# A change to a kernel

A Trainium2 kernel in raw Bass. Each change is traced through the code before it is run; then its result is given, and at the end why.

## The inputs

From the reference program:

~~~python
kernel_name = 'mk_dlrm_tower_d1_rec_r8_f8fbd5'
~~~

The reference program's inputs, by name, type and shape:

~~~text
r_dense_x: float32 [512, 128]
ids: int32 [512, 26]
tbl_0: float32 [1000, 128]
tbl_1: float32 [1250, 128]
tbl_2: float32 [12500, 128]
tbl_3: float32 [125000, 128]
tbl_4: float32 [1250, 128]
tbl_5: float32 [1000, 128]
tbl_6: float32 [1250, 128]
tbl_7: float32 [1250, 128]
tbl_8: float32 [1000, 128]
tbl_9: float32 [12500, 128]
tbl_10: float32 [1250, 128]
tbl_11: float32 [12500, 128]
tbl_12: float32 [1000, 128]
tbl_13: float32 [12500, 128]
tbl_14: float32 [12500, 128]
tbl_15: float32 [1000, 128]
tbl_16: float32 [12500, 128]
tbl_17: float32 [12500, 128]
tbl_18: float32 [12500, 128]
tbl_19: float32 [1000, 128]
tbl_20: float32 [1250, 128]
tbl_21: float32 [1000, 128]
tbl_22: float32 [1250, 128]
tbl_23: float32 [1250, 128]
tbl_24: float32 [1000, 128]
tbl_25: float32 [1250, 128]
W_top1: float32 [479, 512]
b_top1: float32 [512]
W_top2: float32 [512, 256]
b_top2: float32 [256]
W_top3: float32 [256, 1]
~~~

## The kernel

This version passes the check below.

~~~python
from contextlib import ExitStack
import concourse.bass as bass
from concourse import mybir
F32 = mybir.dt.float32
BF16 = mybir.dt.bfloat16
F16 = mybir.dt.float16
I32 = mybir.dt.int32
ALU = mybir.AluOpType
ACT = mybir.ActivationFunctionType
P = 128
B, D = 512, 128
FIELDS = 26
VECS = FIELDS + 1
QUAD = 32
TILES = B // P
PICKED = [0, 5, 8, 12, 15]
SMALL = 1000
ROWS_EACH = 8
SP_ROWS = SMALL // ROWS_EACH
PARTS = 3
GATHERED = [f for f in range(FIELDS) if f not in PICKED]
K = len(PICKED)
ORDER = PICKED + [FIELDS] + GATHERED
AHEAD = K + 1
BLOCKS = [list(range(k, min(k + 4, VECS))) for k in range(AHEAD, VECS, 4)]
NB = len(BLOCKS)
LOW = NB // 2
FIELD_CUT = ORDER[BLOCKS[LOW][0]]
FIRST = ([("lookup", 0), ("block", 0), ("block", 1), ("lookup", 1), ("block", 2), ("lookup", 2), ("block", 3),
          ("lookup", 3), ("block", 4)] + [("block", k) for k in range(5, NB)] + [("lookup", k) for k in range(4, K)])
GROUP = P // QUAD
GROUPS = P // GROUP
STEPS = (VECS + GROUP - 1) // GROUP
COLS = STEPS * GROUP
SPARE = QUAD - VECS
XROWS = GROUP * SPARE * STEPS
FILL = 8
FILLS = GROUPS // FILL
TP = 3
N1, N2 = 512, 256
C1, C2 = N1 // P, N2 // P
def build(nc, x_t, ids, picked_ids, picked_tables, tables, w1, b1, w2, b2, w3, out):
    ids_v = ids.rearrange("(p t) f -> p t f", t=TILES)
    with ExitStack() as ctx:
        def sb(name, shape, dt=F32):
            return ctx.enter_context(nc.sbuf_tensor(name, shape, dt))
        def pb(name, shape):
            return ctx.enter_context(nc.psum_tensor(name, shape, F32))
        def sem(name):
            return ctx.enter_context(nc.semaphore(name))
        row_no = sb("row_no", [P, ROWS_EACH])
        ids_all = sb("ids_all", [P, 2, B], I32)
        ids_f = sb("ids_f", [P, 2, B], F16)
        hot = sb("hot", [P, 2, ROWS_EACH, B], BF16)
        tbl = sb("tbl", [P, 2, ROWS_EACH, D])
        rest = sb("rest", [P, 2, ROWS_EACH, D])
        part = sb("part", [P, 2, PARTS, ROWS_EACH, D], BF16)
        found = sb("found", [D, AHEAD, B])
        ident = sb("ident", [P, P])
        idx = sb("idx", [P, FIELDS], I32)
        rows = sb("rows", [P, VECS - AHEAD, D])
        xt = sb("xt", [D, P, QUAD])
        zt = sb("zt", [P, STEPS, P])
        w1_sb = sb("w1_sb", [P, STEPS, N1])
        w2_sb = sb("w2_sb", [P, C1, N2])
        w3_sb = sb("w3_sb", [P, C2])
        b1_sb = sb("b1_sb", [P, C1])
        b2_sb = sb("b2_sb", [P, C2])
        h1 = sb("h1", [P, C1, P])
        h2 = sb("h2", [P, C2, P])
        y_sb = sb("y_sb", [P, TILES])
        tp = pb("tp", [P, TP, 4, P])
        gram = pb("gram", [P, 2, FILL, P])
        ps2 = pb("ps2", [P, 4, P])
        def lookup_bank(k):
            return gram[:, k % 2, 0:4, :].rearrange("d a b -> d (a b)")
        def chunk(c):
            return gram[:, c // 2, 4 * (c % 2), :]
        s_sp = sem("sp_cleared")
        s_pool = sem("pool_cleared")
        s_zero = sem("ident_zeroed")
        s_ident = sem("ident_ready")
        s_no = sem("row_no_ready")
        s_pad = sem("pads_zeroed")
        s_ids = [sem(f"picked_ids_in_{i}") for i in range(2)]
        s_tbl = [sem(f"picked_table_in_{i}") for i in range(2)]
        s_idf = sem("ids_converted")
        s_hi = sem("part_0_ready")
        s_rest = sem("rest_ready")
        s_mid = sem("part_1_ready")
        s_lo = sem("part_2_ready")
        s_hot = sem("one_hot_ready")
        s_look = sem("looked_up")
        s_found = sem("found_copied")
        s_idx = [sem("idx_low_in"), sem("idx_high_in")]
        s_dense = sem("dense_in")
        s_spare = sem("spare_rows_in")
        s_rows = [sem(f"rows_in_{k}") for k in range(NB)]
        s_w1 = sem("w1_in")
        s_w2 = sem("w2_in")
        s_tr = [sem(f"transposed_{k}") for k in range(NB)]
        s_xt = sem("xt_blocks_ready")
        s_xp = sem("xt_picked_ready")
        s_gram = sem("gram_ready")
        s_za = sem("z_copied_act")
        s_zv = sem("z_copied_dve")
        s_l1 = sem("layer1_ready")
        s_h1 = sem("h1_ready")
        s_l2 = sem("layer2_ready")
        s_h2 = sem("h2_ready")
        s_l3 = sem("layer3_ready")
        s_y = sem("y_ready")
        s_out = sem("out_written")
        block = ctx.enter_context(nc.Block())
        gathers = [16 * len(blk) for blk in BLOCKS]
        def z_copies(copy, f, samples, done):
            b0 = GROUP * FILL * f
            for s in samples:
                for q in range(GROUP):
                    last = copy(
                        zt[QUAD * q:QUAD * q + VECS, :, b0 + s:b0 + GROUP * FILL:GROUP].rearrange("p j g -> p g j"),
                        gram[QUAD * s:QUAD * s + VECS, f % 2, :, s * COLS + q:(s + 1) * COLS:GROUP])
            last.then_inc(done, 1)
        @block.sync
        def _(sp):
            def low_ids(t):
                sp.dma_start(idx[:, 0:FIELD_CUT], ids_v[:, bass.ds(t, 1), 0:FIELD_CUT]).then_inc(s_idx[0], 16)
            def high_ids(t):
                sp.dma_start(idx[:, FIELD_CUT:], ids_v[:, bass.ds(t, 1), FIELD_CUT:]).then_inc(s_idx[1], 16)
            def spare_rows(t):
                for q in range(GROUP):
                    n = SPARE * STEPS
                    sp.dma_start(zt[QUAD * q + VECS:QUAD * (q + 1), :, :],
                                 x_t[n * q:n * (q + 1), bass.ds(t, 1), :].rearrange("(i j) t b -> i (j t) b", j=STEPS)
                                 ).then_inc(s_spare, 16)
            low_ids(0)
            high_ids(0)
            for k in range(K):
                if k >= 2:
                    sp.wait_ge(s_idf, k - 1)
                sp.dma_start(ids_all[:, k % 2, :],
                             picked_ids[k:k + 1, :].to_broadcast([P, B])).then_inc(s_ids[k % 2], 16)
                if k >= 2:
                    sp.wait_ge(s_rest, k - 1)
                sp.dma_start(tbl[0:SP_ROWS, k % 2],
                             picked_tables[k].rearrange("(p c) d -> p c d", c=ROWS_EACH)).then_inc(s_tbl[k % 2], 16)
            sp.dma_start(found[:, K, :], x_t[0:D].rearrange("d t b -> d (t b)")).then_inc(s_dense, 16)
            sp.dma_start(w1_sb[:, :, :], w1).then_inc(s_w1, 16)
            spare_rows(0)
            sp.dma_start(w2_sb[:, :, :], w2.rearrange("(c p) n -> p c n", p=P)).then_inc(s_w2, 16)
            sp.dma_start(w3_sb[:, :], w3).then_inc(s_w2, 16)
            sp.dma_start(b1_sb[:, :], b1).then_inc(s_w2, 16)
            sp.dma_start(b2_sb[:, :], b2).then_inc(s_w2, 16)
            with sp.Fori(1, TILES) as t:
                for k in range(LOW):
                    sp.wait_ge(s_tr[k], t + 1)
                sp.sem_inc(s_sp, 1)
                low_ids(t)
                for k in range(LOW, NB):
                    sp.wait_ge(s_tr[k], t + 1)
                sp.sem_inc(s_sp, 1)
                high_ids(t)
                sp.wait_ge(s_l1, C1 * t)
                sp.sem_inc(s_sp, 1)
                spare_rows(t)
            sp.wait_ge(s_y, TILES + 1)
            sp.dma_start(out.rearrange("(p t) o -> p (t o)", t=TILES), y_sb[:, :]).then_inc(s_out, 16)
            sp.wait_ge(s_out, 16)
        @block.gpsimd
        def _(pool):
            pool.iota(row_no[:, :], [[1, ROWS_EACH]], base=0, channel_multiplier=ROWS_EACH,
                      allow_small_or_imprecise_dtypes=True).then_inc(s_no, 1)
            pool.memset(ident[:, :], 0.0).then_inc(s_zero, 1)
            pool.wait_ge(s_zero, 1)
            pool.affine_select(out=ident[:, :], in_=ident[:, :], compare_op=ALU.not_equal, fill=1.0,
                               base=0, pattern=[[-1, P]], channel_multiplier=1).then_inc(s_ident, 1)
            with pool.Fori(0, TILES) as t:
                for k, blk in enumerate(BLOCKS):
                    if k in (0, LOW):
                        pool.wait_ge(s_idx[k // LOW], 16 * t + 16)
                        for m in (range(LOW) if k == 0 else range(LOW, NB)):
                            pool.wait_ge(s_tr[m], t + 1)
                        pool.sem_inc(s_pool, 1)
                    for p in blk:
                        f = ORDER[p]
                        pool.indirect_dma_start(
                            rows[:, p - AHEAD, :], None, tables[f][:, :],
                            bass.IndirectOffsetOnAxis(ap=idx[:, f:f + 1], axis=0),
                        ).then_inc(s_rows[k], 16)
        @block.scalar
        def _(act):
            def copy(dst, src):
                return act.activation(dst, src, ACT.Copy)
            def convert_ids(k):
                i = k % 2
                act.wait_ge(s_ids[i], 16 * (k // 2 + 1))
                if k >= 2:
                    act.wait_ge(s_hot, k - 1)
                copy(ids_f[:, i, :], ids_all[:, i, :]).then_inc(s_idf, 1)
            def part0(k):
                i = k % 2
                act.wait_ge(s_tbl[i], 16 * (k // 2 + 1))
                if k >= 2:
                    act.wait_ge(s_look, k - 1)
                copy(part[0:SP_ROWS, i, 0], tbl[0:SP_ROWS, i]).then_inc(s_hi, 1)
            def part1(k):
                act.wait_ge(s_rest, k + 1)
                copy(part[0:SP_ROWS, k % 2, 1], rest[0:SP_ROWS, k % 2]).then_inc(s_mid, 1)
            act.sem_inc(s_h1, 1)
            act.sem_inc(s_y, 1)
            for k in range(2):
                convert_ids(k)
                part0(k)
            part1(0)
            for k in range(K):
                if k + 1 < K:
                    part1(k + 1)
                if k + 2 < K:
                    convert_ids(k + 2)
                act.wait_ge(s_look, k + 1)
                copy(found[:, k, :], lookup_bank(k)).then_inc(s_found, 1)
                if k + 2 < K:
                    part0(k + 2)
            act.wait_ge(s_found, K)
            act.wait_ge(s_dense, 16)
            act.wait_ge(s_w2, 64)
            def tile(t, follows):
                if follows:
                    act.wait_ge(s_gram, FILLS * t)
                copy(xt[:, :, 0:AHEAD].rearrange("d b k -> d k b"),
                     found[:, :, bass.ds(t * P, P)]).then_inc(s_xp, 1)
                if follows:
                    act.wait_ge(s_l1, C1 * t)
                for f in range(FILLS):
                    act.wait_ge(s_gram, FILLS * t + (f + 1))
                    z_copies(copy, f, (0, 1), s_za)
                for c in range(C1):
                    act.wait_ge(s_l1, C1 * t + (c + 1))
                    act.activation(h1[:, c, :], chunk(c), ACT.Relu, bias=b1_sb[:, c:c + 1]).then_inc(s_h1, 1)
                act.wait_ge(s_l2, t + 1)
                for c in range(C2):
                    act.activation(h2[:, c, :], ps2[:, c, :], ACT.Relu, bias=b2_sb[:, c:c + 1]).then_inc(s_h2, 1)
                act.wait_ge(s_l3, t + 1)
                copy(y_sb[:, bass.ds(t, 1)], ps2[:, C2, 0:1]).then_inc(s_y, 1)
            tile(0, False)
            with act.Fori(1, TILES) as t:
                tile(t, True)
        @block.vector
        def _(dve):
            dve.memset(xt[:, :, VECS:QUAD], 0.0).then_inc(s_pad, 1)
            dve.wait_ge(s_no, 1)
            def one_hot(k):
                dve.wait_ge(s_idf, k + 1)
                if k >= 2:
                    dve.wait_ge(s_look, k - 1)
                for c in range(ROWS_EACH):
                    last = dve.tensor_scalar(hot[0:SP_ROWS, k % 2, c, :], ids_f[0:SP_ROWS, k % 2, :],
                                             row_no[0:SP_ROWS, c:c + 1], None, ALU.is_equal)
                last.then_inc(s_hot, 1)
            def left(k, n, before, done):
                whole, to = ((tbl, rest), (rest, part[:, :, PARTS - 1]))[n]
                dve.wait_ge(before, k + 1)
                dve.tensor_tensor(to[0:SP_ROWS, k % 2], whole[0:SP_ROWS, k % 2], part[0:SP_ROWS, k % 2, n],
                                  ALU.subtract).then_inc(done, 1)
            def xt_block(t, k):
                blk = BLOCKS[k]
                dve.wait_ge(s_tr[k], t + 2)
                dve.tensor_copy(xt[:, :, blk[0]:blk[-1] + 1],
                                tp[:, k % TP, 0:len(blk), :].rearrange("d f b -> d b f")).then_inc(s_xt, 1)
            def z_fills(t):
                for f in range(FILLS):
                    dve.wait_ge(s_gram, FILLS * t + (f + 1))
                    z_copies(dve.tensor_copy, f, (2, 3), s_zv)
            def tile(t):
                dve.wait_ge(s_gram, FILLS * t)
                for k in range(NB):
                    xt_block(t, k)
                dve.wait_ge(s_l1, C1 * t)
                z_fills(t)
            one_hot(0)
            left(0, 0, s_hi, s_rest)
            for what, k in FIRST:
                if what == "block":
                    xt_block(0, k)
                    continue
                if k + 1 < K:
                    one_hot(k + 1)
                left(k, 1, s_mid, s_lo)
                if k + 1 < K:
                    left(k + 1, 0, s_hi, s_rest)
            z_fills(0)
            with dve.Fori(1, TILES) as t:
                tile(t)
        @block.tensor
        def _(pe):
            for k in range(NB):
                pe.sem_inc(s_tr[k], 1)
            def lookup(k):
                i = k % 2
                pe.wait_ge(s_hot, k + 1)
                if k >= 2:
                    pe.wait_ge(s_found, k - 1)
                for n, ready in enumerate((s_hi, s_mid, s_lo)):
                    pe.wait_ge(ready, k + 1)
                    for c in range(ROWS_EACH):
                        last = pe.matmul(lookup_bank(k), part[0:SP_ROWS, i, n, c, :], hot[0:SP_ROWS, i, c, :],
                                         start=n == 0 and c == 0, stop=n == PARTS - 1 and c == ROWS_EACH - 1)
                last.then_inc(s_look, 1)
            def transposes(t, k, follows):
                pe.wait_ge(s_rows[k], gathers[k] * t + gathers[k])
                if k >= TP:
                    pe.wait_ge(s_xt, NB * t + (k - TP + 1))
                elif follows:
                    pe.wait_ge(s_xt, NB * t)
                for i, p in enumerate(BLOCKS[k]):
                    last = pe.transpose(tp[:, k % TP, i, :], rows[:, p - AHEAD, :], ident[:, :])
                last.then_inc(s_tr[k], 1)
            def products(t, f):
                if f >= 2:
                    for done in (s_za, s_zv):
                        pe.wait_ge(done, FILLS * t + (f - 1))
                else:
                    pe.wait_ge(s_h1, C1 * t + 1)
                for g in range(FILL):
                    b0 = (f * FILL + g) * GROUP
                    last = pe.matmul(
                        gram[:, f % 2, g, 0:GROUP * COLS].rearrange("p (s v) -> p s v", s=GROUP),
                        xt[:, b0:b0 + GROUP, :].rearrange("d s v -> d (s v)"),
                        xt[:, b0:b0 + GROUP, 0:COLS], start=True, stop=True)
                last.then_inc(s_gram, 1)
            def layer1(c):
                for j in range(STEPS):
                    last = pe.matmul(chunk(c), w1_sb[:, j, c * P:(c + 1) * P], zt[:, j, :],
                                     start=j == 0, stop=j == STEPS - 1)
                last.then_inc(s_l1, 1)
            def layer2(t, j):
                pe.wait_ge(s_h1, C1 * t + (j + 2))
                for c in range(C2):
                    last = pe.matmul(ps2[:, c, :], w2_sb[:, j, c * P:(c + 1) * P], h1[:, j, :],
                                     start=j == 0 and c == 0, stop=j == C1 - 1, skip_group_check=True)
                if j == C1 - 1:
                    last.then_inc(s_l2, 1)
            def layer3(t):
                pe.wait_ge(s_h2, C2 * t + C2)
                for c in range(C2):
                    last = pe.matmul(ps2[:, C2, 0:1], h2[:, c, :], w3_sb[:, c:c + 1],
                                     start=c == 0, stop=c == C2 - 1)
                last.then_inc(s_l3, 1)
            def all_products(t):
                pe.wait_ge(s_xt, NB * t + NB)
                pe.wait_ge(s_xp, t + 1)
                for f in range(FILLS):
                    products(t, f)
            def layers(t):
                pe.wait_ge(s_spare, 16 * GROUP * t + 16 * GROUP)
                for done in (s_za, s_zv):
                    pe.wait_ge(done, FILLS * t + FILLS)
                layer1(0)
                layer1(1)
                pe.wait_ge(s_y, t + 1)
                for j in range(2, C1):
                    layer2(t, j - 2)
                    layer1(j)
                layer2(t, C1 - 2)
            for what, k in FIRST:
                if what == "lookup":
                    lookup(k)
                else:
                    if k == 0:
                        pe.wait_ge(s_ident, 1)
                    transposes(0, k, False)
            pe.wait_ge(s_pad, 1)
            pe.wait_ge(s_w1, 16)
            pe.wait_ge(s_w2, 64)
            with pe.Fori(0, TILES - 1) as t:
                all_products(t)
                transposes(t + 1, 0, True)
                layers(t)
                transposes(t + 1, 1, True)
                layer2(t, C1 - 1)
                transposes(t + 1, 2, True)
                layer3(t)
                for k in range(3, NB):
                    transposes(t + 1, k, True)
            all_products(TILES - 1)
            layers(TILES - 1)
            layer2(TILES - 1, C1 - 1)
            layer3(TILES - 1)
def pair_rows():
    row = {}
    for i in range(VECS):
        for j in range(i + 1, VECS):
            row[i, j] = len(row)
    pairs = len(row)
    nothing = pairs + D
    out = [[nothing] * STEPS for _ in range(P)]
    for q in range(GROUP):
        for r in range(QUAD):
            for j in range(STEPS):
                b = GROUP * j + q
                if r >= VECS:
                    out[QUAD * q + r][j] = pairs + min((q * SPARE + r - VECS) * STEPS + j, D)
                elif r < b < VECS:
                    out[QUAD * q + r][j] = row[min(ORDER[r], ORDER[b]), max(ORDER[r], ORDER[b])]
    return out
def kernel(**inputs):
    import numpy as np
    import concourse.bacc as bacc
    from concourse.bass_utils import run_bass_kernel_spmd as run
    nc = bacc.Bacc("TRN2", target_bir_lowering=False, num_devices=1)
    arrays = {}
    def give(name, a):
        arrays[name] = np.ascontiguousarray(a)
        return nc.dram_tensor(name, a.shape, mybir.dt.from_np(arrays[name].dtype), kind="ExternalInput").ap()
    w1 = np.asarray(inputs["W_top1"])
    padded = np.concatenate([w1, np.zeros((1, N1), w1.dtype)])
    ids, x = np.asarray(inputs["ids"]), np.asarray(inputs["r_dense_x"])
    args = [
        give("x_t", np.concatenate([x, np.zeros((B, XROWS - D), x.dtype)], 1).reshape(P, TILES, XROWS).transpose(2, 1, 0)),
        give("ids", ids),
        give("picked_ids", ids.reshape(P, TILES, FIELDS)[:, :, PICKED].transpose(2, 1, 0).reshape(K, B)),
        give("picked_tables", np.stack([np.asarray(inputs[f"tbl_{f}"]) for f in PICKED])),
        {f: give(f"tbl_{f}", inputs[f"tbl_{f}"]) for f in GATHERED},
        give("w1", padded[np.array(pair_rows())]),
        give("b1", np.asarray(inputs["b_top1"]).reshape(C1, P).T),
        give("w2", inputs["W_top2"]),
        give("b2", np.asarray(inputs["b_top2"]).reshape(C2, P).T),
        give("w3", np.asarray(inputs["W_top3"]).reshape(C2, P).T),
    ]
    out = nc.dram_tensor("y", (B, 1), F32, kind="ExternalOutput").ap()
    build(nc, *args, out)
    return run(nc, [arrays], core_ids=[0]).results[0]["y"]
~~~

## The check

Each version is built for the chip and then run in the instruction-level simulator with its race detector on. The run must end, and the outputs must be finite and agree with the reference within bounds. A version can fail by a data race, a semaphore race, a deadlock, NaN or inf, wrong values, a read of memory that it has not written, or a refusal by the build. The simulator fills memory that was never written with NaN and refuses most reads of bytes that still belong to an earlier tile. The race detector takes semaphore waits and drains, with what follows from them, as order. Queue order serves between TensorE's matmuls and transposes, except in the row-tile case below; on another engine it does not order a compute instruction's write after an earlier compute instruction's read, whatever the distance. It also counts as data races, when nothing orders them, two engines on one PSUM bank and 32-partition quadrant, reads included; two matmuls from different row tiles of one tiling mode into one bank and quadrant; and two Pool instructions in which different Q7 cores both read or both write the same 16 partitions, the cores being counted from each operand's start partition. A wait on an engine's compute instruction covers its earlier compute instructions. Most reads of SBUF or PSUM bytes last written under another tensor's name are refused, padding included.

## Change 1, to the kernel above

~~~diff
--- before.py
+++ after.py
@@ -121,6 +121,11 @@
                         zt[QUAD * q:QUAD * q + VECS, :, b0 + s:b0 + GROUP * FILL:GROUP].rearrange("p j g -> p g j"),
                         gram[QUAD * s:QUAD * s + VECS, f % 2, :, s * COLS + q:(s + 1) * COLS:GROUP])
             last.then_inc(done, 1)
+        def picked_loads(eng, k):
+            eng.dma_start(ids_all[:, k % 2, :],
+                          picked_ids[k:k + 1, :].to_broadcast([P, B])).then_inc(s_ids[k % 2], 16)
+            eng.dma_start(tbl[0:SP_ROWS, k % 2],
+                          picked_tables[k].rearrange("(p c) d -> p c d", c=ROWS_EACH)).then_inc(s_tbl[k % 2], 16)
         @block.sync
         def _(sp):
             def low_ids(t):
@@ -135,15 +140,8 @@
                                  ).then_inc(s_spare, 16)
             low_ids(0)
             high_ids(0)
-            for k in range(K):
-                if k >= 2:
-                    sp.wait_ge(s_idf, k - 1)
-                sp.dma_start(ids_all[:, k % 2, :],
-                             picked_ids[k:k + 1, :].to_broadcast([P, B])).then_inc(s_ids[k % 2], 16)
-                if k >= 2:
-                    sp.wait_ge(s_rest, k - 1)
-                sp.dma_start(tbl[0:SP_ROWS, k % 2],
-                             picked_tables[k].rearrange("(p c) d -> p c d", c=ROWS_EACH)).then_inc(s_tbl[k % 2], 16)
+            for k in range(2):
+                picked_loads(sp, k)
             sp.dma_start(found[:, K, :], x_t[0:D].rearrange("d t b -> d (t b)")).then_inc(s_dense, 16)
             sp.dma_start(w1_sb[:, :, :], w1).then_inc(s_w1, 16)
             spare_rows(0)
@@ -206,8 +204,9 @@
             def part1(k):
                 act.wait_ge(s_rest, k + 1)
                 copy(part[0:SP_ROWS, k % 2, 1], rest[0:SP_ROWS, k % 2]).then_inc(s_mid, 1)
-            act.sem_inc(s_h1, 1)
-            act.sem_inc(s_y, 1)
+                if k + 2 < K:
+                    act.wait_ge(s_idf, k + 1)
+                    picked_loads(act, k + 2)
             for k in range(2):
                 convert_ids(k)
                 part0(k)
@@ -351,17 +350,27 @@
                 pe.wait_ge(s_xp, t + 1)
                 for f in range(FILLS):
                     products(t, f)
-            def layers(t):
+            def layers(t, following):
+                steps = iter(following)
+                next(steps, None)
+                next(steps, None)
                 pe.wait_ge(s_spare, 16 * GROUP * t + 16 * GROUP)
                 for done in (s_za, s_zv):
                     pe.wait_ge(done, FILLS * t + FILLS)
                 layer1(0)
+                next(steps, None)
                 layer1(1)
                 pe.wait_ge(s_y, t + 1)
                 for j in range(2, C1):
                     layer2(t, j - 2)
                     layer1(j)
+                    next(steps, None)
                 layer2(t, C1 - 2)
+                next(steps, None)
+                layer2(t, C1 - 1)
+                for _ in steps:
+                    pass
+                layer3(t)
             for what, k in FIRST:
                 if what == "lookup":
                     lookup(k)
@@ -374,18 +383,9 @@
             pe.wait_ge(s_w2, 64)
             with pe.Fori(0, TILES - 1) as t:
                 all_products(t)
-                transposes(t + 1, 0, True)
-                layers(t)
-                transposes(t + 1, 1, True)
-                layer2(t, C1 - 1)
-                transposes(t + 1, 2, True)
-                layer3(t)
-                for k in range(3, NB):
-                    transposes(t + 1, k, True)
+                layers(t, (transposes(t + 1, k, True) for k in range(NB)))
             all_products(TILES - 1)
-            layers(TILES - 1)
-            layer2(TILES - 1, C1 - 1)
-            layer3(TILES - 1)
+            layers(TILES - 1, ())
 def pair_rows():
     row = {}
     for i in range(VECS):
~~~

### Trace

1. The hunks, in order.
 - Hunk 1 adds `picked_loads(eng, k)`: one DMA into `ids_all[:, k % 2, :]` (semaphore `s_ids[k % 2]`) and one into `tbl[0:SP_ROWS, k % 2]` (`s_tbl[k % 2]`).
 - Hunk 2: the sync loop over K = 5 loads becomes `for k in range(2): picked_loads(sp, k)`, and the waits on `s_idf` and `s_rest` go.
 - Hunk 3: `part1(k)` on ACT gains `act.wait_ge(s_idf, k + 1)` and `picked_loads(act, k + 2)`. The lines `act.sem_inc(s_h1, 1)` and `act.sem_inc(s_y, 1)` are deleted.
 - Hunk 4: `layers(t, following)` pulls transposes from a generator, and takes in `layer2(t, C1 - 1)` and `layer3(t)`.
 - Hunk 5: the callers pass a generator of `transposes(t + 1, k, True)`, or `()` for the last tile.

2. Constants: K = 5, AHEAD = 6, VECS = 27. The blocks start at 6, 10, 14, 18, 22 and 26, so NB = 6 and LOW = 3. GROUP = 4, GROUPS = 32, FILL = 8, FILLS = 4, C1 = 4, C2 = 2, TILES = 4.

3. Hunks 1 and 2: loads 0 and 1 go to slots 0 and 1 and raise `s_ids[0]`, `s_ids[1]`, `s_tbl[0]` and `s_tbl[1]` to 16 each. These are first writes to fresh slots, so the missing waits (which applied only for k >= 2) are not needed here. Loads 2, 3 and 4 come from `part1(0)`, `part1(1)` and `part1(2)`. All five tables are loaded once.

4. Does load 2 overwrite `tbl` slot 0 while it is still read? The readers of table 0 are `part0(0)` on ACT and `left(0, 0, s_hi, s_rest)` on DVE. The DVE one waits `s_hi >= 1`, the completion of `part0(0)`, and then increments `s_rest`. `part1(0)` begins with `act.wait_ge(s_rest, 1)`, so both reads are over before the DMA is issued. For load 4 the wait is `s_rest >= 3`, which is after table 2. That suspicion closes on `act.wait_ge(s_rest, k + 1)`.

5. Does load 2 overwrite `ids_all` slot 0 under `convert_ids(0)`? Queue order on ACT would not be enough, but `act.wait_ge(s_idf, k + 1)` waits for that copy's completion. At k = 2 it asks for 3, and `convert_ids(2)` has been issued at loop trip 0, before `part1(2)` at trip 1. The value is reachable.

6. Can two DMAs share `s_ids[0]` in flight? The Trainium skill's page on DMA warns that a shared semaphore can fill from a later DMA's early engine completions. Load 2 is issued only after `s_idf >= 1`, and `convert_ids(0)` had waited `s_ids[0] >= 16`. Similarly `part0(0)` had waited `s_tbl[0] >= 16` before load 2's table DMA. So each count is full before the next increment starts, although sync issued the first and ACT the second. The DMA from ACT is also a plain copy without a cast, which the same page allows there.

7. Does ACT block itself in the lookup phase?
 - Before the loop, `part1(0)` needs `s_rest` 1, which needs only `s_hi` 1 and DVE's `one_hot(0)`. It then issues load 2.
 - Trip 0: `part1(1)` needs `s_rest` 2; DVE reaches `left(1, 0, ...)` after `left(0, 1, s_mid, s_lo)`, with `s_mid` 1 given by `part1(0)`. Load 3 goes out. `convert_ids(2)` needs `s_ids[0] >= 32`, from load 2, and `s_hot >= 1`.
 - `part0(2)` needs `s_tbl[0] >= 32` and `s_look >= 1`, both supplied.
 - Trip 1: `part1(2)` needs `s_rest` 3, after DVE's `xt_block(0, 0)` and `xt_block(0, 1)`; PE's transposes of those blocks follow `lookup(0)`. Load 4 goes out.
 - Last trip: k = 4 has no `part1`, no conversion and no load, and waits `s_look >= 5`.
 So the lookup phase runs through.

8. Hunk 3's deletions. Who increments `s_h1` now? The only remaining increment is in `tile`: `act.activation(h1[:, c, :], chunk(c), ACT.Relu, ...).then_inc(s_h1, 1)`. It sits behind `act.wait_ge(s_l1, C1 * t + (c + 1))`. The only waiters are `pe.wait_ge(s_h1, C1 * t + 1)` in `products` for f < 2 and `pe.wait_ge(s_h1, C1 * t + (j + 2))` in `layer2`. Both offsets still count one extra.

9. PE at the first trip, t = 0. `all_products(0)` waits `s_xt >= 6`, which the six blocks of `FIRST` deliver, and `s_xp >= 1`, which ACT's `tile(0, False)` delivers with its first copy. Then `products(0, 0)` takes the else branch and waits `s_h1 >= 1`. The semaphore is at 0.

10. Can ACT supply that 1? After the `s_xp` copy, `tile(0, False)` waits `s_gram >= 1`. `s_gram` is incremented only by `last.then_inc(s_gram, 1)` at the end of `products`, which PE has not passed. ACT's first `s_h1` increment lies later still, behind `s_l1 >= 1`, from `layer1(0)`. PE waits on ACT and ACT on PE. DVE waits in `z_fills(0)` for `s_gram >= 1`, and sync at `s_l1 >= C1 * t`, so no other engine breaks the cycle.

11. Were the deleted increments moved? The five hunks add no `sem_inc` and no changed threshold: `products`, `layer2` and the `s_y` waits are untouched. `s_y` has the same gap: `pe.wait_ge(s_y, t + 1)` at t = 0 comes before the tile's only `s_y` increment, and sync's final `sp.wait_ge(s_y, TILES + 1)` asks for 5 where four tiles give 4.

12. Hunk 4, briefly. The generator is pulled twice at the top, then after `layer1(0)`, at j = 2, at j = 3 and after `layer2(t, C1 - 2)`: six pulls for six blocks. Blocks 3 to 5 wait for `s_xt` values from DVE, which needs `s_gram` 4(t + 1) and the earlier `z_fills`, neither of which depends on later layers. `transposes` write only `tp`, separate from `gram` and `ps2`. With `()` each `next(steps, None)` does nothing. This reordering is sound by itself.

13. Weighing: the new loads are ordered on every reused slot, and the moved transposes close. The cycle of steps 9 and 10 is met on every schedule at the first `products` call, earlier than the `s_y` faults. Nothing before it races. The forecast is a deadlock with PE at `s_h1 >= 1` and ACT at `s_gram >= 1`.

Verdict before the run: it deadlocks (chance of passing: 2 in 100).

### Result

The version deadlocked.

~~~text
DeadlockException: Deadlock detected!
simulate(): machine quiescent with 64 timeline(s) still parked — deadlock:
  core 0 I-141: parked on SemWait { wait: SyncWait { sync_type: semaphore, id: 118, ant_name: Some("idx_low_in"), wait_mode: sem_ge_reg, wait_value: None, wait_reg: Some("Pool_tmp_137") }, receive_overhead_ns: 8 }
  core 0 I-278: parked on SemWait { wait: SyncWait { sync_type: semaphore, id: 138, ant_name: Some("gram_ready"), wait_mode: sem_ge_imm, wait_value: Some(1), wait_reg: None }, receive_overhead_ns: 8 }
  core 0 I-490: parked on SemWait { wait: SyncWait { sync_type: semaphore, id: 138, ant_name: Some("gram_ready"), wait_mode: sem_ge_imm, wait_value: Some(1), wait_reg: None }, receive_overhead_ns: 7 }
[cut]
~~~

## Trying a fix

Steps 8 to 11 found it: the two `gram_ready` lines, I-278 and I-490, want 1, which the blocked `products(0, 0)` never supplies. PE's `s_h1` line is likely among those cut. Restoring both deleted ACT increments also mends `s_y`, with every threshold unchanged.

~~~diff
--- before.py
+++ after.py
@@ -208,4 +208,6 @@
                     act.wait_ge(s_idf, k + 1)
                     picked_loads(act, k + 2)
+            act.sem_inc(s_h1, 1)
+            act.sem_inc(s_y, 1)
             for k in range(2):
                 convert_ids(k)
~~~

ACT raises `s_h1` and `s_y` to 1 before its first conversion, so `products(0, 0)` passes, `layer2` again counts finished `h1` chunks, and the last `s_y` wait for 5 is reached. The patch adds no data access. The risk is a fault hidden behind the deadlock in the moved loads or transposes: slot reuse there rests on `s_idf` and `s_rest`, and blocks 3 to 5 need only `s_xt` values available before the later layers. A pass is likely. Chance of passing: 94 in 100.

The patched version passed the check.

The pass confirms that the missing start-up counts were the fault; the patched version was not run on a chip. The patch cures it, adds no surplus wait and gives up none of the new loads or moved transposes; the run tested those two together, not each alone. PE's parked line was a guess at left-out lines. The forecast's "need only" is false: blocks 3 to 5 also wait on `pe.wait_ge(s_rows[k], ...)`.

## Why change 1 failed

The deciding rule comes from the code: a wait needs enough increments that do not themselves depend on that wait. Before the change, ACT raised both semaphores unconditionally ahead of its lookup work, so each threshold that counts one extra could be met. The same rule covers `pe.wait_ge(s_y, t + 1)` and sync's `TILES + 1`. A chip would hang too (not run), since engines synchronize only through semaphores.

The trace in hindsight. Steps 8 to 10 decided it and hold. Recounted, six blocks, six generator pulls and `s_y` at 4 against 5 hold as well. The second fault, on `s_y` in step 11, was real by the code but masked by the first; the patched version lacks it, because it restores that increment too. The doubts over slot reuse, the shared load semaphores and the moved transposes are settled for the simulator by the patched version, which keeps all of them. No deciding step rested on a left-out line.

To carry over. When a change deletes a start-up semaphore increment, list every wait whose threshold counts it and check that each can still be met by increments that do not lie behind it.
